# A change to a kernel

A Trainium2 kernel in raw Bass. Each change is traced through the code before it is run; then its result is given, and at the end why.

## The inputs

From the reference program:

~~~python
kernel_name = 'mk_conv_attn_hybrid_d2_conv_nchw512_r4_289ad9'
~~~

The reference program's inputs, by name, type and shape:

~~~text
x: float32 [16, 128, 16, 16]
L0_conv_Wq: float32 [16, 128]
L0_conv_bq: float32 [16]
L0_conv_Wk: float32 [16, 128]
L0_conv_bk: float32 [16]
L0_conv_Wv: float32 [128, 128]
L0_conv_bv: float32 [128]
L0_conv_gamma: float32 [1]
L1_attn_Wq: float32 [128, 128]
L1_attn_Wk: float32 [128, 128]
L1_attn_Wv: float32 [128, 128]
L1_attn_Wo: float32 [128, 128]
L1_ffn_router_w: float32 [128, 8]
L1_ffn_router_b: float32 [8]
L1_ffn_w1: float32 [8, 128, 256]
L1_ffn_b1: float32 [8, 256]
L1_ffn_wg: float32 [8, 256, 256]
L1_ffn_bg: float32 [8, 256]
L1_ffn_wv: float32 [8, 256, 256]
L1_ffn_bv: float32 [8, 256]
L1_ffn_w2: float32 [8, 256, 128]
L1_ffn_b2: float32 [8, 128]
~~~

## The kernel

This version passes the check below. Parts that the changes do not touch are left out, as marked.

~~~python
from contextlib import ExitStack
import concourse.bass as bass
import numpy as np
from concourse import mybir
F32 = mybir.dt.float32
F32R = mybir.dt.float32r
BF16 = mybir.dt.bfloat16
U32 = mybir.dt.uint32
I32 = mybir.dt.int32
ALU = mybir.AluOpType
ACT = mybir.ActivationFunctionType
AX = mybir.AxisListType
B = 16
C = 128
N = 256
P = 128
TPB = N // P
NT = B * TPB
TOK = B * N
KD = 16
H = 8
HD = 16
E = 8
TOP = 2
FF = 256
GN_EPS = 1e-5
LN_EPS = 1e-5
SCALE = 0.25
RING = 3
STACK = 6 * HD
QROWS = STACK + 3
LOADS = 6
PART = 32
ROW = C + 2
PAIR = 2 * P
SLOTS = TOK + PAIR
MAXT = TOK // PAIR
ST = 39
assert ST >= (TOP * TOK + E * (PAIR - 1)) // PAIR
LANES = 12
WORDS = -(-ST // 8)
ROUTE = 22
GN = ((0, 1), (1, 4), (4, 8), (8, B))
RAMP = 4
LAST_GROUP = RAMP + 1
EXPERT_AT = {2: 2, 3: 3, 4: 6, 5: 9, 6: 12, 7: 16}
SPARE = ST - TOP * TOK // PAIR
PADS = E + SPARE
FIRST_COLS = (("gavg", P), ("ident", P), ("wkv", C + KD), ("wq", KD), ("bkv", C + KD), ("bq", 1), ("gamma", 1))
LATER_COLS = (("lower", P), ("awq", C), ("awk", C), ("awv", C), ("awo", 2 * C), ("rw", E), ("rb", E),
              ("target", 2 * NT), ("prefer", E), ("first_slot", E), ("step", MAXT), ("upto", E * E),
              ("tile_no", ST), ("powers", 8))
N_FIRST = sum(n for _, n in FIRST_COLS)
N_COLS = N_FIRST + sum(n for _, n in LATER_COLS)
def need(eng, sem, items, per=1, cap=None):
    v = items * per
    if isinstance(v, int):
        if cap is not None:
            v = min(v, cap * per)
        if v <= 0:
            return
    eng.wait_ge(sem, v)
def done(eng, sem, images, per=1, extra=0):
    v = images * per + extra
    if isinstance(v, int):
        v = min(v, B * per)
        if v <= 0:
            return
    eng.wait_ge(sem, v)
def waits_after(eng, met, waits, most=None):
    values = []
    for _, items, *more in waits:
        per = more[0] if more else 1
        v = items * per + (more[1] if len(more) > 1 else 0)
        if not isinstance(v, int):
            eng.lower_val(v)
# ... lines 77 to 83 left out
def done_after(eng, met, *waits):
    waits_after(eng, met, waits, B)
def need_after(eng, met, *waits):
    waits_after(eng, met, waits)
def part(t, a):
    return t[:, a:6 - a:5 - 2 * a, :]
def halves(t):
    return t[:].rearrange("p (a n) -> p a n", a=2)
def live(b):
    return not isinstance(b, int) or 0 <= b < B
def within(j):
    return not isinstance(j, int) or 0 <= j < ST
def pick(t, i, n=1):
    return t[:, bass.ds(i, n), :].rearrange("p a n -> p (a n)")
def front(b):
    return RAMP <= b < B
def steps(eng, step, last, first=RAMP - 1):
    for t in range(first, last):
        step(t, t % 2)
def expert_words(eng, packed):
    return [eng.value_load(packed[0:1, g:g + 1], min_val=0, max_val=E ** 8 - 1) for g in range(WORDS)]
def expert_of(eng, words, j):
    return eng.snap((words[j // 8] // E ** (j % 8)) % E)
def constants():
    row = np.arange(P)
    pad = np.zeros((PADS + 1, PAIR, ROW), np.float32)
    pad.view(np.uint32)[PADS] = 0x3F803F80
    pad.view(np.uint32)[:PADS, :, C + 1] = TOP * TOK + np.arange(PADS * PAIR).reshape(PADS, PAIR)
    tok = NT * row[:, None, None] + np.arange(NT)[None, None, :] + TOK * np.arange(TOP)[None, :, None]
    tables = {
        "gavg": np.kron(np.eye(P // 4), np.full((4, 4), 0.25)), "ident": np.eye(P),
# ... lines 115 to 120 left out
    tables["target"] = tok.reshape(P, -1).astype(np.uint32).view(np.float32)
    return tables, pad
def hybrid_block(nc, x, cols, w1_t, b1, wg, bg, wv, bv2, w2, b2, pad, out):
    ctx = ExitStack()
    with ctx:
        def sb(name, shape, dt=F32):
            return ctx.enter_context(nc.sbuf_tensor(name, shape, dt))
        def ps(name, shape, dt=F32):
            return ctx.enter_context(nc.psum_tensor(name, shape, dt))
        def sem(name):
            return ctx.enter_context(nc.semaphore(name))
        X = sb("X", [P, B, N])
        T = sb("T", [P, NT, C])
        A = sb("A", [P, E, 2 * FF])
# ... lines 135 to 170 left out
        mparts = [sb(f"mparts{p}", [P, 3, H * TPB], BF16) for p in range(2)]
        mrow = [sb(f"mrow{p}", [3 * H * TPB, P], BF16) for p in range(2)]
        oT = [sb(f"oT{p}", [P, 16, 32]) for p in range(2)]
        rden = [sb(f"rden{p}", [P, 16]) for p in range(2)]
# ... lines 175 to 217 left out
        table_b = sb("table_b", [P, ST], I32)
        qst = sb("qst", [P, RING, H * N], BF16)
        kst = sb("kst", [P, RING, H * N], BF16)
        vring = sb("vring", [P, RING, TPB * C])
        prob = sb("prob", [P, H, TPB, N])
        MX = [ps(f"MX{i}", [P, 2, N]) for i in range(2)]
        EX = [ps(f"EX{i}", [P, 2, N]) for i in range(2)]
        PV = ps("PV", [P, 2, N])
        W = [ps(f"W{i}", [P, 512]) for i in range(3)]
        scr = nc.dram_tensor("qk_parts", (B, 6, P, N), BF16, kind="Internal").ap()
        slots = nc.dram_tensor("slots", (E * SLOTS + SPARE * PAIR, ROW), F32, kind="Internal").ap()
        res = nc.dram_tensor("res", (TOP * TOK + PADS * PAIR, C), F32, kind="Internal").ap()
# ... lines 230 to 246 left out
        def pair_of_rows(t, flat):
            return t[:].rearrange(flat)[:, 0:2 * ROW].rearrange("p (k c) -> p k c", c=ROW)
        xt_more = sb("xt_more", [P, LANES - 6, 2, ROW])
        xt = ([pair_of_rows(t, "p k n -> p (k n)") for t in kvT] + [pair_of_rows(t, "p a r -> p (a r)") for t in oT]
              + [pair_of_rows(t, "p a r -> p (a r)") for t in onrm]
              + [xt_more[:, p] for p in range(LANES - 6)])
        target = [t[:, :, C + 1:C + 2].bitcast(U32) for t in xt]
        xT = [sb(f"xT{p}", [P, PAIR]) for p in range(2)]
        Ae_both = sb("Ae_both", [P, 2, 2 * FF])
        Ae = [Ae_both[:, p, :] for p in range(2)]
        sg = [halves(t) for t in rest]
        gT_both = sb("gT_both", [P, 2, FF // P, PAIR])
        gT = [gT_both[:, p] for p in range(2)]
        yb = [sb(f"yb{p}", [P, 2, C]) for p in range(2)]
        ys = [sb(f"ys{p}", [P, 2, C]) for p in range(4)]
        fold_w = [wgv[:], Ae_both[:], gT_both[:].rearrange("p q k n -> p q (k n)"),
                  xt_more[:].rearrange("p l k c -> p (l k c)")[:, 0:4 * FF].rearrange("p (k n) -> p k n", k=FF // P)]
        fold_w += [X[:, 4 * i:4 * i + 4, :].rearrange("p (k h) n -> p k (h n)", k=FF // P) for i in range(E - 4)]
        fold_1 = [w1s[:]] + [v[:] for v in ys] + [v[:] for v in yb] + [xT[0][:].rearrange("p (k c) -> p k c", c=C)]
        brow = [v[:] for v in rest]
        y0 = X[:].rearrange("p b n -> p (b n)").rearrange("p (t c) -> p t c", c=C)
        spare = prob[:].rearrange("p h k n -> p (h k n)")
        past = spare[:, 0:ST * E].rearrange("p (j e) -> p j e", e=E)
        pastn = spare[:, ST * E:2 * ST * E].rearrange("p (j e) -> p j e", e=E)
        cmp_ = spare[:, 2 * ST * E:2 * ST * E + E * MAXT].rearrange("p (e j) -> p e j", e=E)
        y1 = prob[:].rearrange("p h k n -> p (h k n)").rearrange("p (t c) -> p t c", c=C)
        banks = [t[:].rearrange("p a n -> p (a n)") for t in (*MX, *EX)] + [
            PV[:].rearrange("p a n -> p (a n)"), W[0][:], W[1][:], W[2][:]]
        gate_b = [t[:] for t in EX]
        val_b = [PV[:], W[0][:].rearrange("p (a n) -> p a n", a=2)]
        y_b = [W[1 + p][:, 0:2 * C].rearrange("p (k c) -> p k c", c=C) for p in range(2)]
        fin = [t[:].rearrange("p r n -> p (r n)").bitcast(F32)[:, 0:B // 2 * N].rearrange("p (b n) -> p b n", n=N)
               for t in (qst, kst)]
        names = """one_ld x_ld0 x_ld1 x_ld2 x_ld3 warm_ok f_ld c_ld z_pool z_dve g_bn g_ag g_sq g_m2 g_mm g_all g_sqm g_var
            g_eps g_rstd g_shift idb_ok xn_ok xs_ok kv_mm kv_ok q_mm q_ok vk_mm vk_ok out_mm x1_ok
            t1_mm T_ok bn1 agg1 nm1_ok ve1_ok rs1_ok nb1_ok tn1_ok t2_mm xnT_ok qk_mm hi_ok rest_ok
            mid_ok lo_ok v_mm v_ok vaug_ok parts_st stack_ld mx_mm mx_ok mp0 mr0 mp1 mp2 mT_mm mT_ok
            mrow_ld ex_mm ex_ok pv_mm oT_ok rden_ok onrm_ok ao_ok wo_mm t2_ok bn2 agg2 nm2_ok ve2_ok
            rs2_ok nb2_ok tn2_ok t3_mm x2T_ok rt_mm lg_ok z_cum ones_ok w_ld fold_ld0 fold_ld1 fold_ld2 fold_ld3 fold_ld4 fold_ld5 fold_ld6 fold_ld7 bgv_ld bgvT_mm bgvT_ok
            fold_mm A_ok fbias_mm brow_ok browT_mm bias_ok route lexp_ok rank_mm copy_ok tag_ok gate_ok
            row_st0 row_st1 cend_ok cnt_mm cnt_ok tab tab_ok pad_st pad2_st slot_ld0 slot_ld1
            slot_ld2 slot_ld3 slot_ld4 slot_ld5 slot_ld6 slot_ld7 slot_ld8 slot_ld9 slot_ld10 slot_ld11 xT_mm xT_ok Ae_ok gate_mm val_mm sg_ok gT_ok
            y_mm yb_ok ys_ok b2_ld res_st0 res_st1 res_st2 res_st3 sum fin_mm fin_ok out_st
            y_ld0 y_ld1 y_ld2 y_ld3""".split()
        s = {n: sem(n) for n in names}
        def pad_slots(eng, experts, pad_ok):
            eng.wait_ge(s["cnt_ok"], 1)
            for e in experts:
                n_e = eng.value_load(cnt_i[0:1, e:e + 1], min_val=0, max_val=TOK)
                eng.dma_start(slots[bass.ds(n_e + e * SLOTS, PAIR), :], pad[e]).then_inc(s[pad_ok], 16)
        def rows_sent(eng, b, q):
            if not isinstance(b, int) or b >= 0:
                eng.wait_ge(s[f"row_st{q}"], TOP * TPB * ((b - q) * 8 + 16))
        block = ctx.enter_context(nc.Block())
        @block.sync
        def _(sp):
            def load_images(g):
                lo, hi = GN[g]
                sp.dma_start(X[:, lo:hi, :], x[lo:hi].rearrange("b c n -> c b n")).then_inc(s[f"x_ld{g}"], 16)
            def load_expert(e):
                if e >= 4:
                    sp.wait_ge(s["xn_ok"], 4 * (e - 3))
                    sp.wait_ge(s["xs_ok"], 4 * (e - 3))
                sp.dma_start(fold_1[e], w1_t[e].rearrange("(k f) d -> f k d", f=P)).then_inc(s[f"fold_ld{e}"], 16)
                for n, w in enumerate((wg, wv)):
                    sp.dma_start(fold_w[e][:, :, n * FF:(n + 1) * FF], w[e].rearrange("(k f) n -> f k n", f=P)
                                 ).then_inc(s[f"fold_ld{e}"], 16)
            for g in range(len(GN)):
                load_images(g)
            sp.dma_start(kst[STACK:QROWS, :, :].rearrange("p r n -> p (r n)").bitcast(F32),
                         pad[PADS].rearrange("p c -> (p c)")[0:(QROWS - STACK) * RING * H * N // 2].rearrange(
                             "(p n) -> p n", p=QROWS - STACK)).then_inc(s["one_ld"], 16)
            load_expert(0)
            load_expert(1)
            def step(t, p):
                b, q = t - 4, p
                if live(b):
                    ring = b % RING if isinstance(b, int) else sp.snap(b % RING)
                    done(sp, s["mT_ok"], b + 1)
                    for part in range(3):
                        d = qst[STACK + part:STACK + part + 1, bass.ds(ring, 1), :]
                        sp.dma_start(d.rearrange("p o (r t) -> p (o r) t", t=P),
                                     mrow[q][part * H * TPB:(part + 1) * H * TPB, :]
                                     ).then_inc(s["mrow_ld"], 16)
                b = t - 2
                if live(b):
                    ring = b % RING if isinstance(b, int) else sp.snap(b % RING)
                    done_after(sp, (s["x_ld0"], 16), (s["parts_st"], b + 1, 16),
                               (s["ex_mm"], b - RING + 1, H))
                    src = scr[bass.ds(b, 1)].rearrange("o a (d h) t -> (o a d) h t", h=H)
                    for dst, runs in ((qst, ((0, 3), (0, 2), (0, 1))), (kst, ((3, 6), (4, 6), (5, 6)))):
                        row = 0
                        for lo, hi in runs:
                            n = (hi - lo) * HD
                            sp.dma_start(dst[row:row + n, bass.ds(ring, 1), :].rearrange("p o (h t) -> p (o h) t", h=H),
                                         src[lo * HD:hi * HD]).then_inc(s["stack_ld"], 16)
                            row += n
                b, q = t - 1, 1 - p
                if live(b):
                    done(sp, s["hi_ok"], b + 1)
                    done(sp, s["mid_ok"], b + 1)
                    done(sp, s["lo_ok"], b + 1)
                    sp.dma_start(scr[bass.ds(b, 1)].rearrange("o a p t -> (o p) a t"),
                                 parts[q][:]).then_inc(s["parts_st"], 16)
                for e, at in EXPERT_AT.items():
                    if t == at:
                        load_expert(e)
                if t == RAMP + 1:
                    sp.dma_start(b1c[:], b1.rearrange("e f k -> f e k")).then_inc(s["bgv_ld"], 16)
                    for n, v in enumerate((bg, bv2)):
                        sp.dma_start(bgvr[2 * E * n:2 * E * (n + 1), :], v.rearrange("e (k f) -> (e k) f", f=P)
                                     ).then_inc(s["bgv_ld"], 16)
                if t == RAMP + 4:
                    sp.dma_start(b2s[:], b2.partition_broadcast(P)).then_inc(s["b2_ld"], 16)
                if t == RAMP + 6:
                    sp.dma_start(slots[E * SLOTS:, :].rearrange("(a r) c -> a (r c)", a=P),
                                 pad[E:PADS].rearrange("t p c -> (t p) c").rearrange("(a r) c -> a (r c)", a=P)
                                 ).then_inc(s["pad_st"], 16)
                if t == RAMP:
                    sp.dma_start(w2s[:], w2.rearrange("e (k f) c -> f e k c", f=P)).then_inc(s["w_ld"], 16)
            steps(sp, step, B + 5, 0)
            pad_slots(sp, range(E // 2), "pad_st")
            sp.wait_ge(s["vk_mm"], B)
            sp.wait_ge(s["pad_st"], 16 * (E // 2 + 1))
            sp.wait_ge(s["pad2_st"], 16 * (E // 2))
            for p in range(2):
                sp.wait_ge(s[f"row_st{p}"], 16 * 4 * B // 2)
            sp.wait_ge(s["tab_ok"], 2)
            sp.wait_ge(s["onrm_ok"], B)
            sp.wait_ge(s["ao_ok"], B)
            sp.wait_ge(s["fold_mm"], E)
            sp.wait_ge(s["fbias_mm"], E)
            for j in range(ST):
                if j >= LANES:
                    i = j - LANES
                    sp.wait_ge(s[f"res_st{i % 4}"], 32 * (i // 4 + 1))
                first = sp.value_load(table_b[0:1, j:j + 1], min_val=0, max_val=E * SLOTS + (SPARE - 1) * PAIR)
                sp.dma_start(xt[j % LANES], slots[bass.ds(first, PAIR), :].rearrange("(p k) c -> p k c", k=2)
                             ).then_inc(s[f"slot_ld{j % LANES}"], 16)
            for lane in range(4):
# ... lines 387 to 401 left out
        def _(pool):
# ... lines 403 to 406 left out
            for p in range(2):
                pool.memset(vaug[p][:, :, :, HD:HD + 1], 1.0).then_inc(s["z_pool"], 1)
            def group_roots(lo, hi, again):
                pool.wait_ge(s["g_eps"], again + 1)
                pool.tensor_tensor(grstd[:, lo:hi], gvar[:, lo:hi], neg_half[:, lo:hi],
                                   ALU.pow).then_inc(s["g_rstd"], 1)
            group_roots(*GN[0], 0)
# ... lines 414 to 417 left out
            def scatter_rows(b, q, n):
                done_after(pool, met, (s["route"], b + 1, ROUTE), (s["copy_ok"], b + 1),
                           (s["tag_ok"], b + 1), (s["gate_ok"], b + 1))
                for k in range(TPB):
                    pool.indirect_dma_start(
                        out=slots, out_offset=bass.IndirectOffsetOnAxis(ap=dest[q][:, n, k:k + 1], axis=0),
                        in_=rows[q][:, n, k, :], in_offset=None).then_inc(s[f"row_st{q}"], 16)
            def lo_parts(b, q):
                done(pool, s["mid_ok"], b + 1)
                done(pool, s["parts_st"], b - 1, 16)
                pool.tensor_tensor(part(parts[q], 2), halves(rest[q]), part(parts[q], 1),
                                   ALU.subtract).then_inc(s["lo_ok"], 1)
            def root_of_t(b):
                root(b, b % 2, nm1, ve1, rs1, nb1, "nm1_ok", "ve1_ok", "rs1_ok", "nb1_ok", "tn1_ok")
            def step(t, p):
                o = 1 - p
                b, q = t - 5, o
                if live(b):
                    done(pool, s["rden_ok"], b + 1)
                    done(pool, s["ao_ok"], b - 1)
                    pool.tensor_tensor(onrm[q][:], oT[q][:],
                                       rden[q][:].rearrange("p (a o) -> p a o", o=1).broadcast_to([P, 16, 32]),
                                       ALU.mult).then_inc(s["onrm_ok"], 1)
                if live(t - 7):
                    scatter_rows(t - 7, o, 0)
                if live(t - 1):
                    lo_parts(t - 1, o)
                if live(t - 7):
                    scatter_rows(t - 7, o, 1)
                b, q = t - 3, o
                if live(b):
                    m = mneg[q][:].rearrange("p h k -> p (h k)")
                    done_after(pool, met, (s["mx_ok"], b + 1, H), (s["mT_mm"], b - 1))
                    pool.tensor_scalar(mparts[q][:, 0, :], m, 1.0, 0.0, ALU.mult, ALU.add).then_inc(s["mp0"], 1)
                    done(pool, s["mp0"], b + 1)
                    pool.tensor_tensor(mrest[q][:], m, mparts[q][:, 0, :], ALU.subtract).then_inc(s["mr0"], 1)
                    done_after(pool, met, (s["mr0"], b + 1))
                    pool.tensor_scalar(mparts[q][:, 1, :], mrest[q][:], 1.0, 0.0, ALU.mult,
                                       ALU.add).then_inc(s["mp1"], 1)
                    done(pool, s["mp1"], b + 1)
                    pool.tensor_tensor(mparts[q][:, 2, :], mrest[q][:], mparts[q][:, 1, :],
                                       ALU.subtract).then_inc(s["mp2"], 1)
                if t == LAST_GROUP:
                    group_roots(*GN[3], 3)
                b, q = t, p
                if front(b):
                    root(b, q, nm1, ve1, rs1, nb1, "nm1_ok", "ve1_ok", "rs1_ok", "nb1_ok", "tn1_ok")
                b, q = t - 5, o
                if live(b):
                    root(b, q, nm2, ve2, rs2, nb2, "nm2_ok", "ve2_ok", "rs2_ok", "nb2_ok", "tn2_ok")
            def root(b, q, nm, ve, rs, nb, nm_ok, ve_ok, rs_ok, nb_ok, used):
                done(pool, s[used], b - 1, TPB)
                done(pool, s[ve_ok], b + 1)
                pool.tensor_tensor(rs[q][:], ve[q][:], neg_half[:, 0:TPB], ALU.pow).then_inc(s[rs_ok], 1)
                done(pool, s[nm_ok], b + 1)
                done(pool, s[rs_ok], b + 1)
                pool.tensor_tensor(nb[q][:], nm[q][:], rs[q][:], ALU.mult).then_inc(s[nb_ok], 1)
# ... lines 475 to 483 left out
            for j in range(ST):
                for k in range(2):
                    pool.wait_ge(s["ys_ok"], 2 * j + k + 1)
                    pool.indirect_dma_start(
                        out=res, out_offset=bass.IndirectOffsetOnAxis(ap=target[j % LANES][:, k, :], axis=0),
                        in_=ys[j % 4][:, k, :], in_offset=None).then_inc(s[f"res_st{j % 4}"], 16)
        @block.scalar
        def _(act):
# ... lines 492 to 494 left out
            def head_exp(b, h):
                done(act, s["ex_mm"], b, H, h + 1)
                done(act, s["pv_mm"], b - 1, 2, h // 4 + 1)
                act.activation(prob[:, h, :, :], EX[h % 2][:], ACT.Exp, scale=SCALE).then_inc(s["ex_ok"], 1)
            def norm_x(b, p):
                for g in range(len(GN)):
                    if b == GN[g][0]:
                        act.wait_ge(s["g_shift"], 2 * (g + 1))
                done(act, s["q_mm"], b - 1)
                act.activation(xn[p][:], pick(X, b), ACT.Identity, scale=grstd[:, bass.ds(b, 1)],
                               bias=gshift[:, bass.ds(b, 1)]).then_inc(s["xn_ok"], 1)
            def norm_plus_x(b, p):
                done(act, s["x1_ok"], b - 1)
                act.activation(xs[p][:], pick(X, b), ACT.Identity, scale=grstd1[:, bass.ds(b, 1)],
                               bias=gshift[:, bass.ds(b, 1)]).then_inc(s["xs_ok"], 1)
            def layer_norm(b, q, rs, nb, tn, nb_ok, tn_ok, used):
                done_after(act, (s["c_ld"], 16), (s[nb_ok], b + 1), (s[used], b - 1))
                for k in range(TPB):
                    act.activation(tn[:, k, :], pick(T, TPB * b + k), ACT.Identity, scale=rs[q][:, k:k + 1],
                                   bias=nb[q][:, k:k + 1]).then_inc(s[tn_ok], 1)
            def first_norm(b, q):
                layer_norm(b, q, rs1, nb1, tn1[q], "nb1_ok", "tn1_ok", "t2_mm")
            def normed_columns(b, q):
                done(act, s["t2_mm"], b + 1)
                done(act, s["v_mm"], b - 1)
                act.copy(xnT[q][:], W[0][:, 0:N]).then_inc(s["xnT_ok"], 1)
            def vk_columns(b, q):
                done(act, s["vk_mm"], b + 1)
                done(act, s["out_mm"], b - 1)
                act.activation(vkz[q][0:KD, :], W[1][0:KD, 0:C], ACT.Copy,
                               scale=gamma_c).then_inc(s["vk_ok"], 1)
            def query(b, q, bank):
                done(act, s["q_mm"], b + 1)
                act.activation(qz[q][0:KD, :], bank, ACT.Identity, bias=bq_c).then_inc(s["q_ok"], 1)
            def rows_of_t(b):
                done(act, s["t1_mm"], b + 1)
                act.copy(pick(T, TPB * b, TPB), W[2][:, 0:N]).then_inc(s["T_ok"], 1)
            def hi_parts(b, q):
                done(act, s["qk_mm"], b + 1)
                done(act, s["parts_st"], b - 1, 16)
                act.copy(part(parts[q], 0), halves(W[0])).then_inc(s["hi_ok"], 1)
            def mid_parts(b, q):
                done(act, s["rest_ok"], b + 1)
                act.copy(part(parts[q], 1), halves(rest[q])).then_inc(s["mid_ok"], 1)
            def values(b, bank):
                done(act, s["v_mm"], b + 1)
                done(act, s["vaug_ok"], b - RING + 1)
                act.copy(pick(vring, b % RING), bank).then_inc(s["v_ok"], 1)
            def folded(*experts):
                for e in experts:
                    act.wait_ge(s["fold_mm"], e + 1)
                    act.copy(pick(A, e), MX[e % 2][:].rearrange("p a n -> p (a n)")).then_inc(s["A_ok"], 1)
            def step(t, p):
# ... lines 548 to 575 left out
                if live(b):
                    done(act, s["tn2_ok"], b + 1, TPB)
                    act.copy(rows[q][:, 1, :, 0:C], rows[q][:, 0, :, 0:C]).then_inc(s["copy_ok"], 1)
                    act.copy(rows[q][:, :, :, C + 1].bitcast(U32), tgt[:, :, bass.ds(TPB * b, TPB)]).then_inc(s["tag_ok"], 1)
                if live(t - 1):
                    mid_parts(t - 1, o)
                b, q = t - 4, p
                if live(b):
                    done(act, s["v_ok"], b + 1)
                    done(act, s["pv_mm"], b - 1, 2)
                    act.copy(vaug[q][:, :, :, 0:HD].rearrange("p k h d -> p (k h) d"),
                             pick(vring, b % RING).rearrange("p (r d) -> p r d", d=HD)
                             ).then_inc(s["vaug_ok"], 1)
                if t == B + 3:
                    folded(0, 1)
                if live(t - 1):
                    values(t - 1, W[2][:, 0:N])
                b, q = t - 6, p
                if live(b):
                    done(act, s["route"], b, ROUTE, 1)
                    for k in range(TPB):
                        act.activation(lexp[q][:, k, :], lg[q][:, k, :], ACT.Exp,
                                       bias=lneg[q][:, k, :]).then_inc(s["lexp_ok"], 1)
                if e:
                    for h in range(3):
                        head_exp(t - 4, h)
                if front(t):
                    rows_of_t(t)
                if e:
                    head_exp(t - 4, 3)
                    head_exp(t - 4, 4)
                if e:
                    head_exp(t - 4, 5)
                if t >= RAMP and live(t + 1):
                    norm_x(t + 1, o)
                if e:
                    head_exp(t - 4, 6)
                if e:
                    head_exp(t - 4, 7)
                if t >= RAMP and live(t + 1):
                    norm_plus_x(t + 1, o)
                b, q = t - 3, o
                if live(b):
                    done(act, s["mT_mm"], b + 1)
                    done(act, s["mrow_ld"], b - 1, 48)
                    act.copy(mrow[q][:], W[2][0:3 * H * TPB, 0:P // 2].bitcast(BF16)).then_inc(s["mT_ok"], 1)
                if t == B + 4:
                    folded(4, 5)
                if t == B + 5:
                    folded(6, 7)
            act.wait_ge(s["f_ld"], 16)
            act.dma_start(cs[:, N_FIRST:], cols[:, N_FIRST:]).then_inc(s["c_ld"], 16)
            norm_x(0, 0)
            norm_plus_x(0, 0)
            spare_q, spare_v = EX[0][0:KD, 0, :], PV[:, 0, :]
            query(0, 0, spare_q)
            vk_columns(0, 0)
            rows_of_t(0)
            norm_x(1, 1)
            first_norm(0, 0)
            normed_columns(0, 0)
            query(1, 1, spare_q)
            vk_columns(1, 1)
            norm_plus_x(1, 1)
            hi_parts(0, 0)
            norm_x(2, 0)
            rows_of_t(1)
            mid_parts(0, 0)
            values(0, spare_v)
            norm_plus_x(2, 0)
            query(2, 0, spare_q)
            vk_columns(2, 0)
            norm_x(3, 1)
            rows_of_t(2)
            norm_plus_x(3, 1)
            first_norm(1, 1)
            query(3, 1, spare_q)
            normed_columns(1, 1)
            vk_columns(3, 1)
            hi_parts(1, 1)
            rows_of_t(3)
# ... lines 657 to 661 left out
            words = expert_words(act, packed)
            act.wait_ge(s["lo_ok"], B)
            act.wait_ge(s["fold_mm"], E)
            act.wait_ge(s["fbias_mm"], E)
            act.wait_ge(s["bias_ok"], 2)
            for j in range(-2, ST + 1):
# ... lines 668 to 673 left out
                if within(i):
# ... lines 675 to 677 left out
                    for k in range(2):
                        act.activation(sg[q][:, k, :], gate_b[q][:, k, :], ACT.Silu,
                                       bias=bias[:, bass.ds(e, 1), k:k + 1].rearrange("p o n -> p (o n)")
                                       ).then_inc(s["sg_ok"], 1)
                i, q = j - 1, (j - 1) % 2
# ... lines 683 to 693 left out
        def _(dve):
            for z in (qz[0], qz[1], vkz[0], vkz[1]):
                dve.memset(z[:], 0.0).then_inc(s["z_dve"], 1)
            for z in (cum[1], mask[1]):
                dve.memset(z[:], 0.0).then_inc(s["z_cum"], 1)
            def channel_stats(lo, hi):
                for b in range(lo, hi):
                    for g in range(len(GN)):
                        if b == GN[g][0]:
                            dve.wait_ge(s[f"x_ld{g}"], 16)
                    dve.bn_stats(gstat[:, b, :], X[:, b, :]).then_inc(s["g_bn"], 1)
            def channel_moments(lo, hi, again):
                dve.wait_ge(s["g_bn"], hi)
                for b in range(lo, hi):
                    dve.bn_aggr(gagg[:, b, :], gstat[:, b, :]).then_inc(s["g_ag"], 1)
                dve.wait_ge(s["g_ag"], hi)
                v = slice(lo, hi)
                dve.tensor_tensor(gtmp[:, v], gagg[:, v, 0], gagg[:, v, 0], ALU.mult).then_inc(s["g_sq"], 1)
                dve.wait_ge(s["g_sq"], again + 1)
                dve.tensor_tensor(gagg[:, v, 1], gagg[:, v, 1], gtmp[:, v], ALU.add).then_inc(s["g_m2"], 1)
            def group_variance(lo, hi, again, means=None):
                v = slice(lo, hi)
                if means is None:
                    means = MX[0][:, 0, 2 * lo:2 * hi]
                dve.wait_ge(s["g_mm"], again + 1)
                dve.tensor_copy(gall[:, v, :].rearrange("p b k -> p (b k)"), means).then_inc(s["g_all"], 1)
                dve.wait_ge(s["g_all"], again + 1)
                dve.tensor_tensor(gtmp[:, v], gall[:, v, 0], gall[:, v, 0], ALU.mult).then_inc(s["g_sqm"], 1)
                dve.wait_ge(s["g_sqm"], again + 1)
                dve.tensor_tensor(gvar[:, v], gall[:, v, 1], gtmp[:, v], ALU.subtract).then_inc(s["g_var"], 1)
                dve.wait_ge(s["g_var"], again + 1)
                dve.tensor_scalar(gvar[:, v], gvar[:, v], GN_EPS, None, ALU.add).then_inc(s["g_eps"], 1)
            def group_scales(lo, hi, again):
                v = slice(lo, hi)
                dve.wait_ge(s["g_rstd"], again + 1)
                dve.scalar_tensor_tensor(gshift[:, v], gall[:, v, 0], -1.0, grstd[:, v], ALU.mult,
                                         ALU.mult).then_inc(s["g_shift"], 1)
                dve.tensor_scalar(grstd1[:, v], grstd[:, v], 1.0, None, ALU.add).then_inc(s["g_shift"], 1)
# ... lines 732 to 738 left out
            def over(v, n):
                return v.broadcast_to([P, v.shape[1], n])
            def along(v, k):
                return v.rearrange("p (o n) -> p o n", o=1).broadcast_to([P, k, v.shape[1]])
            def router(b, q):
                n = [0]
                def did(ins):
                    n[0] += 1
                    ins.then_inc(s["route"], 1)
                def wait():
                    done(dve, s["route"], b, ROUTE, n[0])
# ... lines 750 to 806 left out
            def row_max(b, p, c):
                k, pair = c // 4, c % 4
                done(dve, s["mx_mm"], b, H, c + 1)
                if c == 0:
                    done(dve, s["mp2"], b - 1)
                dve.tensor_reduce(mneg[p][:, 2 * pair:2 * pair + 2, k], MX[c % 2][:], AX.X, ALU.max,
                                  negate=True).then_inc(s["mx_ok"], 1)
            def stats(b, q, st, ag, ve, nm, ready, bn, agg, ve_ok, nm_ok, used, route):
                done_after(dve, met, (s[ready], b + 1))
                for k in range(TPB):
                    dve.bn_stats(st[q][:, k, :], pick(T, TPB * b + k)).then_inc(s[bn], 1)
                next(route, None)
                for k in range(TPB):
                    done_after(dve, met, (s[used], b - 1), (s[bn], b, TPB, k + 1))
                    dve.bn_aggr(ag[q][:, k, :], st[q][:, k, :]).then_inc(s[agg], 1)
                next(route, None)
                done(dve, s[agg], b + 1, TPB)
                dve.tensor_scalar(ve[q][:], ag[q][:, :, 1], LN_EPS, None, ALU.add).then_inc(s[ve_ok], 1)
                dve.tensor_scalar(nm[q][:], ag[q][:, :, 0], -1.0, None, ALU.mult).then_inc(s[nm_ok], 1)
            def key_values(b, q):
                done(dve, s["kv_mm"], b + 1)
                done(dve, s["vk_mm"], b - 1)
                dve.tensor_tensor(kvT[q][:], W[1][:, 0:TPB * (C + KD)].rearrange("p (k n) -> p k n", k=TPB),
                                  bkv_b.rearrange("p (o n) -> p o n", o=1).broadcast_to([P, TPB, C + KD]),
                                  ALU.add).then_inc(s["kv_ok"], 1)
            def first_sum(b, q):
                done(dve, s["out_mm"], b + 1)
                done(dve, s["xs_ok"], b + 1)
                done(dve, s["t1_mm"], b - 1)
                dve.tensor_tensor(x1[q][:], W[1][:, 0:N], xs[q][:], ALU.add).then_inc(s["x1_ok"], 1)
            def first_stats(b, q, route):
                stats(b, q, st1, ag1, ve1, nm1, "T_ok", "bn1", "agg1", "ve1_ok", "nm1_ok", "nb1_ok", route)
            def remainder(b, q):
                done(dve, s["hi_ok"], b + 1)
                done(dve, s["lo_ok"], b - 1)
                dve.tensor_tensor(halves(rest[q]), halves(W[0]), part(parts[q], 0),
                                  ALU.subtract).then_inc(s["rest_ok"], 1)
            def bias_rows(i):
                dve.wait_ge(s["lo_ok"], B)
                dve.wait_ge(s["fbias_mm"], 4 * i + 4)
                dve.tensor_copy(brow[i], EX[i][:].rearrange("p a n -> p (a n)")).then_inc(s["brow_ok"], 1)
            def bias_columns(i):
                dve.wait_ge(s["browT_mm"], i + 1)
                v = EX[i][:].rearrange("p a n -> p (a n)").rearrange("p (e m r) -> p e m r", e=E // 2, r=32)
                dve.tensor_tensor(bias[:, 4 * i:4 * i + 4, :].rearrange("p e (n k) -> p e n k", n=2),
                                  v[:, :, :, 0].rearrange("p e (n k) -> p e n k", n=2),
                                  bgv[:, 4 * i:4 * i + 4], ALU.add).then_inc(s["bias_ok"], 1)
            def step(t, p):
                o = 1 - p
                m = live(t - 3)
                def row_maxima(*cs):
                    if m:
                        for c in cs:
                            row_max(t - 3, o, c)
# ... lines 861 to 866 left out
                if live(b):
# ... lines 868 to 871 left out
                    done(dve, s["oT_ok"], b + 1)
                    dve.reciprocal(rden[q][:], oT[q][:, :, HD]).then_inc(s["rden_ok"], 1)
                if t == B + 3:
                    dve.wait_ge(s["bgvT_mm"], 1)
# ... lines 876 to 889 left out
                if live(b):
# ... lines 891 to 894 left out
                    route = router(b, q)
                else:
                    route = iter(())
                def maximum(c):
                    next(route, None)
                    row_maxima(c)
                    next(route, None)
# ... lines 902 to 927 left out
                if t in (LAST_GROUP - 2, LAST_GROUP - 1):
                    lo, hi = GN[3]
                    channel_stats(*((lo, (lo + hi) // 2), ((lo + hi) // 2, hi))[t - LAST_GROUP + 2])
                if t == LAST_GROUP - 1:
                    channel_moments(*GN[3], 3)
# ... lines 933 to 962 left out
            def tab(ins):
                n_tab[0] += 1
                ins.then_inc(s["tab"], 1)
                dve.wait_ge(s["tab"], n_tab[0])
# ... lines 967 to 970 left out
            dve.tensor_copy(cnt_i[:], cnt[:]).then_inc(s["cnt_ok"], 1)
            tab(dve.tensor_tensor(cmp_, cnt[:].rearrange("p (e o) -> p e o", o=1).broadcast_to([P, E, MAXT]),
                                  along(slot_step, E), ALU.is_gt))
            tab(dve.tensor_reduce(tiles_e[:], cmp_, AX.X, ALU.add))
            tab(dve.tensor_tensor(upto[:], along(tiles_e[:], E), upto_c.rearrange("p (a b) -> p a b", a=E),
                                  ALU.mult))
            tab(dve.tensor_reduce(ends[:], upto[:], AX.X, ALU.add))
            tab(dve.tensor_tensor(past, tile_no.rearrange("p (j o) -> p j o", o=1).broadcast_to([P, ST, E]),
                                  along(ends[:], ST), ALU.is_ge))
            tab(dve.tensor_reduce(te[:], past, AX.X, ALU.add))
# ... lines 981 to 997 left out
            for j in range(-2, ST + 1):
# ... lines 999 to 1003 left out
                if within(i):
                    e = expert_of(dve, words, i)
                    need(dve, s["y_mm"], i - 1)
                    dve.wait_ge(s["val_mm"], i + 1)
                    for k in range(2):
                        dve.wait_ge(s["sg_ok"], 2 * i + k + 1)
                        dve.scalar_tensor_tensor(gT[q][:, k, :], val_b[q][:, k, :],
                                                 bias[:, bass.ds(e, 1), 2 + k:3 + k].rearrange("p o n -> p (o n)"),
                                                 sg[q][:, k, :], ALU.add, ALU.mult).then_inc(s["gT_ok"], 1)
                i, q = j - 1, (j - 1) % 2
                if within(i):
                    e = expert_of(dve, words, i)
                    need(dve, s["ys_ok"], i - 1, 2)
                    dve.wait_ge(s["y_mm"], i + 1)
                    dve.tensor_tensor(yb[q][:], y_b[q], b2s[:, bass.ds(e, 1), :].broadcast_to([P, 2, C]),
                                      ALU.add).then_inc(s["yb_ok"], 1)
            for g in range(8):
                if g % 2 == 0:
                    dve.wait_ge(s[f"y_ld{g // 2}"], 32)
                v = slice(g * (NT // 8), (g + 1) * (NT // 8))
                dve.tensor_tensor(y0[:, v, :], y0[:, v, :], y1[:, v, :], ALU.add).then_inc(s["sum"], 1)
        @block.tensor
        def _(pe):
            def group_means(lo, hi, again, means=None):
                pe.wait_ge(s["g_m2"], again + 1)
                if means is None:
                    means = MX[0][:, 0, 2 * lo:2 * hi]
                pe.matmul(means, gavg, gagg[:, lo:hi, :].rearrange("p b k -> p (b k)"),
                          start=True, stop=True).then_inc(s["g_mm"], 1)
            pe.wait_ge(s["f_ld"], 16)
            group_means(*GN[0], 0)
            pe.wait_ge(s["z_dve"], 4)
            def stack(t, b, h, lo=0, n=N, rows=STACK):
                v = t[0:rows, bass.ds(b % RING, 1), h * N + lo:h * N + lo + n]
                return v.rearrange("p o n -> p (o n)")
            def max_scores(b, c):
                k, pair = c // 4, c % 4
                if c == 0:
                    done(pe, s["stack_ld"], b + 1, 16 * LOADS)
                done(pe, s["mx_ok"], b, H, c - 1)
                if b == 0 and c == 0:
                    pe.wait_ge(s["g_all"], 3)
                for u in range(2):
                    h = 2 * pair + u
                    mm = pe.matmul(MX[c % 2][:, u, :], stack(qst, b, h, k * P, P), stack(kst, b, h),
                                   start=True, stop=True)
                mm.then_inc(s["mx_mm"], 1)
            def exp_scores(b, h):
                if h == 0:
                    done(pe, s["mrow_ld"], b + 1, 48)
                done(pe, s["ex_ok"], b, H, h - 1)
                for k in range(TPB):
                    mm = pe.matmul(EX[h % 2][:, k, :], stack(kst, b, h, k * P, P, QROWS),
                                   stack(qst, b, h, rows=QROWS), start=True, stop=True)
                mm.then_inc(s["ex_mm"], 1)
            def weigh(b, q, g):
                if g == 0:
                    done(pe, s["vaug_ok"], b + 1)
                    done(pe, s["oT_ok"], b)
                done(pe, s["ex_ok"], b, H, 4 * g + 4)
                for k in range(TPB):
                    for j in range(4):
                        mm = pe.matmul(PV[32 * j:32 * j + 32, g, :], vaug[q][:, k, 4 * g + j, :],
                                       prob[:, 4 * g + j, k, :], start=(k == 0), stop=(k == TPB - 1))
                mm.then_inc(s["pv_mm"], 1)
            def key_values(b, q):
                done(pe, s["xn_ok"], b + 1)
                done(pe, s["x1_ok"], b)
                for k in range(TPB):
                    mm = pe.matmul(W[1][:, k * (C + KD):(k + 1) * (C + KD)], xn[q][:, k * P:(k + 1) * P],
                                   wkv, start=True, stop=True)
                mm.then_inc(s["kv_mm"], 1)
            def query(b, q, bank):
                if b < RAMP:
                    done(pe, s["q_ok"], b)
                pe.matmul(bank, wq, xn[q][:], start=True, stop=True).then_inc(s["q_mm"], 1)
            def value_by_key(b, q):
                done(pe, s["kv_ok"], b + 1)
                for k in range(TPB):
                    mm = pe.matmul(W[1][0:KD, 0:C], kvT[q][:, k, C:C + KD], kvT[q][:, k, 0:C],
                                   start=(k == 0), stop=(k == TPB - 1))
                mm.then_inc(s["vk_mm"], 1)
            def conv_output(b, q):
                done(pe, s["vk_ok"], b + 1)
                done(pe, s["q_ok"], b + 1)
                pe.matmul(W[1][:, 0:N], vkz[q][:], qz[q][:], start=True, stop=True).then_inc(s["out_mm"], 1)
            def rows_of_t(b, q):
                done(pe, s["x1_ok"], b + 1)
                if b < RAMP:
                    done(pe, s["T_ok"], b)
                for k in range(TPB):
                    mm = pe.transpose(W[2][:, k * P:(k + 1) * P], x1[q][:, k * P:(k + 1) * P], ident)
                mm.then_inc(s["t1_mm"], 1)
            def normed_columns(b, q):
                done(pe, s["tn1_ok"], b + 1, TPB)
                for k in range(TPB):
                    mm = pe.transpose(W[0][:, k * P:(k + 1) * P], tn1[q][:, k, :], ident)
                mm.then_inc(s["t2_mm"], 1)
            def query_keys(b, q):
                done(pe, s["xnT_ok"], b + 1)
                pe.matmul(W[0][:, 0:N], awq, xnT[q][:], start=True, stop=True)
                pe.matmul(W[0][:, N:2 * N], awk, xnT[q][:], start=True, stop=True).then_inc(s["qk_mm"], 1)
            def values(b, q, bank):
                if b < RAMP:
                    done(pe, s["v_ok"], b)
                for k in range(TPB):
                    mm = pe.matmul(bank[:, k * C:(k + 1) * C], xnT[q][:, k * P:(k + 1) * P], awv,
                                   start=True, stop=True)
                mm.then_inc(s["v_mm"], 1)
            def fold(e, k):
                if k == 0:
                    pe.wait_ge(s[f"fold_ld{e}"], 48)
                    pe.wait_ge(s["mx_ok"], B * H)
                    need(pe, s["A_ok"], e - 1)
                    if e == 1:
                        pe.wait_ge(s["bgvT_ok"], 1)
                mm = pe.matmul(MX[e % 2][:].rearrange("p a n -> p (a n)"), fold_1[e][:, k, :], fold_w[e][:, k, :],
                               start=(k == 0), stop=(k == FF // P - 1))
                if k == FF // P - 1:
                    mm.then_inc(s["fold_mm"], 1)
            def fold_whole(*experts):
                for e in experts:
                    for k in range(FF // P):
                        fold(e, k)
            def fold_bias(*experts):
                for e in experts:
                    pe.wait_ge(s[f"fold_ld{e}"], 48)
                    pe.wait_ge(s["ex_ok"], B * H)
                    i, at = e // 4, e % 4 * P
                    for k in range(FF // P):
                        for n in range(4):
                            mm = pe.matmul(EX[i][32 * n:32 * n + 32].rearrange("p a n -> p (a n)")[:, at:at + P],
                                           b1c[:, e, k:k + 1].broadcast_to([P, 32]),
                                           fold_w[e][:, k, n * P:(n + 1) * P],
                                           start=(k == 0), stop=(k == FF // P - 1))
                    mm.then_inc(s["fbias_mm"], 1)
            def bias_to_columns(i):
                pe.wait_ge(s["brow_ok"], i + 1)
                for n in range(4):
                    mm = pe.transpose(EX[i][:].rearrange("p a n -> p (a n)")[:, n * P:(n + 1) * P],
                                      brow[i][:, n * P:(n + 1) * P], ident)
                mm.then_inc(s["browT_mm"], 1)
            def step(t, p):
                o = 1 - p
                def maxima(*cs):
                    if live(t - 3):
                        for c in cs:
                            max_scores(t - 3, c)
                def exps(*hs):
                    if live(t - 4):
                        for h in hs:
                            exp_scores(t - 4, h)
# ... lines 1156 to 1164 left out
                if live(b):
                    done_after(pe, (s["c_ld"], 16), (s["mp2"], b + 1), (s["T_ok"], t), (s["v_ok"], t - 1))
                    pe.transpose(W[2][0:3 * H * TPB, 0:P // 2].bitcast(BF16),
                                 mparts[q][:].rearrange("p a r -> p (a r)"), idb[:]).then_inc(s["mT_mm"], 1)
                b, q = t - 7, o
                if live(b):
                    done(pe, s["route"], b, ROUTE, ROUTE - 4)
                    done(pe, s["T_ok"], t)
                    done(pe, s["mT_ok"], t - 3)
                    pe.matmul(W[2][:, 0:TPB * E], tri[:], mask[q][:].rearrange("p k e -> p (k e)"),
                              start=True, stop=False)
# ... lines 1176 to 1189 left out
                if live(b):
                    done(pe, s["tn2_ok"], b + 1, TPB)
                    done(pe, s["T_ok"], t)
                    done(pe, s["mT_ok"], t - 3)
                    done(pe, s["route"], t - 7, ROUTE, ROUTE - 3)
                    for k in range(TPB):
                        mm = pe.transpose(W[2][:, k * P:(k + 1) * P], rows2[q][:, k, :], ident)
                    mm.then_inc(s["t3_mm"], 1)
                if t == B + 3:
                    pe.wait_ge(s["bgv_ld"], 48)
                    pe.wait_ge(s["mx_ok"], B * H)
                    pe.transpose(MX[1][:, 0, 0:4 * E], bgvr[:], ident[0:4 * E, 0:4 * E]).then_inc(s["bgvT_mm"], 1)
                    fold_whole(0)
                if live(t - 1):
                    query_keys(t - 1, o)
                if front(t):
                    done(pe, s["x2T_ok"], t - 5)
                    done(pe, s["T_ok"], t)
                    done(pe, s["mT_ok"], t - 3)
                    query(t, p, W[2][0:KD, 0:N])
                if t == LAST_GROUP:
# ... lines 1211 to 1353 left out
def kernel(**inputs):
# ... lines 1355 to 1358 left out
    def by_head(w):
        return w.T.reshape(C, H, HD).transpose(0, 2, 1).reshape(C, C)
# ... lines 1361 to 1379 left out
    for name, v in arrays.items():
        arrays[name] = v = np.ascontiguousarray(v)
        aps[name] = nc.dram_tensor(f"in_{name}", v.shape, mybir.dt.from_np(v.dtype), kind="ExternalInput").ap()
    out = nc.dram_tensor("out_0_dram", (B, C, N), F32, kind="ExternalOutput").ap()
# ... lines 1384 to 1387 left out
~~~

## The check

Each version is built for the chip and then run in the instruction-level simulator with its race detector on. The run must end, and the outputs must be finite and agree with the reference within bounds. A version can fail by a data race, a semaphore race, a deadlock, NaN or inf, wrong values, a read of memory that it has not written, or a refusal by the build. The simulator fills memory that was never written with NaN and refuses most reads of bytes that still belong to an earlier tile. The race detector takes semaphore waits and drains, with what follows from them, as order. Queue order serves between TensorE's matmuls and transposes, except in the row-tile case below; on another engine it does not order a compute instruction's write after an earlier compute instruction's read, whatever the distance. It also counts as data races, when nothing orders them, two engines on one PSUM bank and 32-partition quadrant, reads included; two matmuls from different row tiles of one tiling mode into one bank and quadrant; and two Pool instructions in which different Q7 cores both read or both write the same 16 partitions, the cores being counted from each operand's start partition. A wait on an engine's compute instruction covers its earlier compute instructions. Most reads of SBUF or PSUM bytes last written under another tensor's name are refused, padding included.

## Change 1, to the kernel above

~~~diff
--- before.py
+++ after.py
@@ -29,7 +29,7 @@
 RING = 3
 STACK = 6 * HD
 QROWS = STACK + 3
-LOADS = 6
+LOADS = 4
 PART = 32
 ROW = C + 2
 PAIR = 2 * P
@@ -323,24 +323,22 @@
                 if live(b):
                     ring = b % RING if isinstance(b, int) else sp.snap(b % RING)
                     done(sp, s["mT_ok"], b + 1)
-                    for part in range(3):
-                        d = qst[STACK + part:STACK + part + 1, bass.ds(ring, 1), :]
-                        sp.dma_start(d.rearrange("p o (r t) -> p (o r) t", t=P),
-                                     mrow[q][part * H * TPB:(part + 1) * H * TPB, :]
-                                     ).then_inc(s["mrow_ld"], 16)
+                    sp.dma_start(qst[STACK:QROWS, bass.ds(ring, 1), :].rearrange("a o (r t) -> a (o r) t", t=P),
+                                 mrow[q][:].rearrange("(a r) t -> a r t", a=3)).then_inc(s["mrow_ld"], 16)
                 b = t - 2
                 if live(b):
                     ring = b % RING if isinstance(b, int) else sp.snap(b % RING)
                     done_after(sp, (s["x_ld0"], 16), (s["parts_st"], b + 1, 16),
                                (s["ex_mm"], b - RING + 1, H))
-                    src = scr[bass.ds(b, 1)].rearrange("o a (d h) t -> (o a d) h t", h=H)
-                    for dst, runs in ((qst, ((0, 3), (0, 2), (0, 1))), (kst, ((3, 6), (4, 6), (5, 6)))):
-                        row = 0
-                        for lo, hi in runs:
-                            n = (hi - lo) * HD
-                            sp.dma_start(dst[row:row + n, bass.ds(ring, 1), :].rearrange("p o (h t) -> p (o h) t", h=H),
-                                         src[lo * HD:hi * HD]).then_inc(s["stack_ld"], 16)
-                            row += n
+                    src = scr[b].rearrange("a (d h) t -> a d (h t)", h=H)
+                    half = 4 * HD
+                    for dst, first, again, last in ((qst, src[0:2], 0, src[0:3:2]), (kst, src[4:6], 1, src[3:6:2])):
+                        to = dst[0:half, ring, :].rearrange("(r a d) n -> r a d n", r=2, d=HD)
+                        v = (first.rearrange("a d (o n) -> o a d n", o=1) if again == 0
+                             else first.rearrange("a (o d) n -> a o d n", o=1))
+                        sp.dma_start(to, v.broadcast_to([2, 2, HD, H * N])).then_inc(s["stack_ld"], 16)
+                        sp.dma_start(dst[half:STACK, ring, :].rearrange("(a d) n -> a d n", d=HD), last
+                                     ).then_inc(s["stack_ld"], 16)
                 b, q = t - 1, 1 - p
                 if live(b):
                     done(sp, s["hi_ok"], b + 1)
@@ -617,7 +615,7 @@
                 b, q = t - 3, o
                 if live(b):
                     done(act, s["mT_mm"], b + 1)
-                    done(act, s["mrow_ld"], b - 1, 48)
+                    done(act, s["mrow_ld"], b - 1, 16)
                     act.copy(mrow[q][:], W[2][0:3 * H * TPB, 0:P // 2].bitcast(BF16)).then_inc(s["mT_ok"], 1)
                 if t == B + 4:
                     folded(4, 5)
@@ -1050,7 +1048,7 @@
                 mm.then_inc(s["mx_mm"], 1)
             def exp_scores(b, h):
                 if h == 0:
-                    done(pe, s["mrow_ld"], b + 1, 48)
+                    done(pe, s["mrow_ld"], b + 1, 16)
                 done(pe, s["ex_ok"], b, H, h - 1)
                 for k in range(TPB):
                     mm = pe.matmul(EX[h % 2][:, k, :], stack(kst, b, h, k * P, P, QROWS),
~~~

### Trace

1. The diff, hunk by hunk.
- `LOADS = 6` becomes `4`. It scales PE's wait on `stack_ld`.
- The three `mrow_ld` DMAs per image become one, from all 48 rows of `mrow[q]` into `qst[STACK:QROWS, ring, :]`.
- The six stack DMAs become four. Two of them broadcast a DRAM source, and `src` is now `scr[b]` viewed as `a d (h t)`.
- ACT's wait on `mrow_ld` changes its per-image unit from 48 to 16.
- PE's wait in `exp_scores` changes likewise.

2. Which part is which? `part(t, a)` is `t[:, a:6 - a:5 - 2 * a, :]`. For a=0 it selects indices 0 and 5, for a=1 indices 1 and 4, for a=2 indices 2 and 3. The first of each pair is the query half and the second the key half. Query hi, mid and lo are therefore 0, 1 and 2; key hi, mid and lo are 5, 4 and 3.

3. Old row blocks of 16: qst holds 0,1,2,0,1,0 and kst holds 3,4,5,4,5,5. The products are 0·3, 1·4, 2·5, 0·4, 1·5 and 0·5.

4. New qst rows 0..63: `to` is `(r a d) n` with r=2, a=2, d=16. `first` is `src[0:2]`, and `o=1` in front is broadcast over r. The blocks are 0,1,0,1. Rows 64..95 take `src[0:3:2]`, which is parts 0 and 2. So qst is 0,1,0,1,0,2.

5. New kst: `first` is `src[4:6]`, and with `again` = 1 the size-1 dim stands second, so each part repeats. The blocks are 4,4,5,5. The last DMA takes `src[3:6:2]`, which is 3 and 5. The pairs are 0·4, 1·4, 0·5, 1·5, 0·3 and 2·5. These are the same six products in another order. The contraction sums all 96 rows, so only fp32 summation order differs, and both `max_scores` and `exp_scores` read the same layout.

6. Do row contents agree within a block? The old `src` split `(d h) t` with head inside d and moved `(h t)` per d. The new one flattens `(h t)`, with stride H·N = 2048 per d, and `dst[..., ring, :]` is 2048 wide. Row d receives the same 2048 values. Shapes are [2,2,16,2048] on both sides of the first DMA, and [2,16,2048] on both sides of the last.

7. Row coverage: 64 rows from the first DMA and 32 from the second give `STACK` = 96. Rows 96..98 of kst are the ones written once under `one_ld`; the new DMAs stop at 95. Rows 96..98 of qst come from the `mrow` DMA. No row is left unwritten.

8. The `mrow` DMA: the source `(a r) t` with a=3 is [3,16,128], where row 16a+r is part a, head/half index r. The destination is partition 96+a, column r·128+t. The old loop sent `mrow[q][part * 16 : ...]` to row `STACK + part`, so the placement is the same. The 16-bit dtype is BF16 on both sides; no cast is made.

9. Do partition splits break addressing? The Trainium skill's DMA page says that an SBUF-side pattern whose non-leading dim steps whole partitions builds and is mis-addressed by the chip. `to` has r stepping 32 rows, a 16 and d 1; `(a d) n` has 16 and 1; the `mrow` source has 16 and 1. Each split is contiguous: 32 = 2·16, 16 = 16·1. As a set each folds exactly to one leading dim of 64, 32 or 48 partitions at step one row, unlike the page's `(k p) f -> p k f`, which reorders. Whether the builder folds them before lowering is not printed. Unfolded, step a would be 16·6144 elements within one partition, far past the tensor's row. This remains open and is the main risk.

10. Dimension count: the kst source is [part, 2], [0, 2], [2048, 16], [1, 2048], and the zero step prevents folding, so four dims remain. The qst source folds a and d (part stride 32768 = 16·2048) to three. The Trainium skill gives no dim limit for a plain DMA. A repeat in the source is allowed by the DMA page; each destination element is named once.

11. Counts. Each image now posts 4·16 = 64 on `stack_ld`, and PE waits `16 * LOADS` per image: b=0 needs 64, b=7 needs 512, b=15 needs 1024. For `mrow_ld`, one DMA gives 16 per image: PE waits 16(b+1), that is 16, 128 and 256. ACT waits 16(b-1): nothing for b=0 and b=1, 96 for b=7, 224 for b=15. All are reachable, and no printed wait keeps the old 48 or 6 units for these two.

12. Could a later `mrow` DMA meet PE's wait early? DMA b+1 needs `mT_ok` at b+2. ACT makes that copy in step t=b+4 after `head_exp(b, ...)`, which waits for `ex_mm` of image b, which PE posts after its own `mrow_ld` wait for b. So DMA b+1 follows that wait. ACT's own wait for b follows `head_exp(b-1)`, which already implies 16b.

13. Could loads for b+1 add to `stack_ld` before PE passes its wait for b? SP issues them after `parts_st` for b+1 and `ex_mm` for b-2; neither printed wait lies behind `max_scores(b, 0)`. The order of the waits and issues there is unaltered; the number of equal increments shrinks. How the detector orders increments on one queue is not printed.

14. Ring reuse: loads into slot b%3 still wait `(s["ex_mm"], b - RING + 1, H)`, so image b-3's `exp_scores` is complete; its `max_scores` came earlier on PE. DMA `mrow` into that slot comes after `mT_ok` of b, which follows `max_scores` of b through `mx_ok` and the `mparts`, and that follows the same load. The scr read waits for 16(b+1) of `parts_st`, as before.

15. Names: `half`, `first`, `again`, `last`, `to` and `v` are local to `step`. b and ring are plain ints, since `steps` is a Python range. The left-out parts of `waits_after` and the kernel builder are not judged.

16. Weighing: algebra, counts, coverage and reuse close. The riskiest new access is the split of SBUF partitions in `to`, with the kst four-dim broadcast next; `(r a d)` being contiguous is what lets it denote the same 64 rows. If it is not folded, the first met fault would be a refusal or a stray access. The forecast leans to a pass, with clear doubt.

Verdict before the run: it passes the check (chance of passing: 57 in 100).

### Result

The version was refused by the build.

~~~text
AssertionError: Cannot rearrange SBTensorHandle or PSumTensorHandle across different partitions
  line 301, in hybrid_block: @block.sync
  line 365, in _: steps(sp, step, B + 5, 0)
  line 102, in steps: step(t, t % 2)
  line 336, in step: to = dst[0:half, ring, :].rearrange("(r a d) n -> r a d n", r=2, d=HD)
~~~

## Why change 1 failed

Another version passed the same check. Against the failing version (the hunks that bear on the fault; 2 others are left out):

~~~diff
--- before.py
+++ after.py
@@ -29,7 +29,7 @@
 RING = 3
 STACK = 6 * HD
 QROWS = STACK + 3
-LOADS = 4
+LOADS = 5
 PART = 32
 ROW = C + 2
 PAIR = 2 * P
@@ -323,8 +323,7 @@
                 if live(b):
                     ring = b % RING if isinstance(b, int) else sp.snap(b % RING)
                     done(sp, s["mT_ok"], b + 1)
-                    sp.dma_start(qst[STACK:QROWS, bass.ds(ring, 1), :].rearrange("a o (r t) -> a (o r) t", t=P),
-                                 mrow[q][:].rearrange("(a r) t -> a r t", a=3)).then_inc(s["mrow_ld"], 16)
+                    sp.dma_start(qst[STACK:QROWS, ring, :].rearrange("a (r t) -> a r t", t=P), mrow[q][:]).then_inc(s["mrow_ld"], 16)
                 b = t - 2
                 if live(b):
                     ring = b % RING if isinstance(b, int) else sp.snap(b % RING)
@@ -332,13 +331,12 @@
                                (s["ex_mm"], b - RING + 1, H))
                     src = scr[b].rearrange("a (d h) t -> a d (h t)", h=H)
                     half = 4 * HD
-                    for dst, first, again, last in ((qst, src[0:2], 0, src[0:3:2]), (kst, src[4:6], 1, src[3:6:2])):
-                        to = dst[0:half, ring, :].rearrange("(r a d) n -> r a d n", r=2, d=HD)
-                        v = (first.rearrange("a d (o n) -> o a d n", o=1) if again == 0
-                             else first.rearrange("a (o d) n -> a o d n", o=1))
-                        sp.dma_start(to, v.broadcast_to([2, 2, HD, H * N])).then_inc(s["stack_ld"], 16)
-                        sp.dma_start(dst[half:STACK, ring, :].rearrange("(a d) n -> a d n", d=HD), last
-                                     ).then_inc(s["stack_ld"], 16)
+                    def twice(v):
+                        return v.rearrange("(o a) d n -> o (a d) n", o=1).broadcast_to([2, v.shape[0] * HD, H * N])
+                    for dst, lo, hi, v in ((qst, 0, half, twice(src[0:2])), (qst, half, STACK, src[0:3:2]),
+                                           (kst, 0, half // 2, twice(src[4:5])), (kst, half // 2, half, twice(src[5:6])),
+                                           (kst, half, STACK, src[3:6:2])):
+                        sp.dma_start(dst[lo:hi, ring, :], v).then_inc(s[f"stack_ld{b % 2}"], 16)
                 b, q = t - 1, 1 - p
                 if live(b):
                     done(sp, s["hi_ok"], b + 1)
~~~

The message settles the rule: the builder will not rearrange an SBUF tensor "across different partitions". The refused line is `to = dst[0:half, ring, :].rearrange("(r a d) n -> r a d n", r=2, d=HD)`. With `half = 4 * HD` it splits 64 partitions into r=2, a=2, d=16, so two later dims would step whole partitions. The refusal comes in the rearrange itself, before `sp.dma_start` is called. SP's `step` meets it at t=2, where b = t - 2 = 0 and the slice of `qst` is taken.

Two more places split partitions in the same way: `dst[half:STACK, ring, :].rearrange("(a d) n -> a d n", d=HD)`, and `mrow[q][:].rearrange("(a r) t -> a r t", a=3)`, first reached at t=4. The build stopped before either, so their refusal is likely but not run.

The passing version cures the fault. It writes plain slices, `sp.dma_start(dst[lo:hi, ring, :], v)`, and leaves the regrouping to the DRAM view through `twice(src[0:2])`. The kst half, whose source had four dims, becomes two DMAs of 32 rows each, which makes five loads and `LOADS = 5`. The `mrow` source becomes `mrow[q][:]`, and only the free dim of the `qst` destination is still split. The DMA page's advice for such blocking is the same: separate DMAs, or the DRAM side.

On a chip. The build refuses this version, so no program exists and nothing reaches a chip.

The trace in hindsight. Step 9 found the right expression and called it the main risk, but left it open. It argued that `(r a d)` is contiguous and "folds exactly to one leading dim", and left the folding to the builder. The check looks at the rearrange call, so a later folding cannot help. Step 16 named a refusal or a stray access there as the first fault if the split is not folded, yet forecast a pass.

The printed passing code gave a hint: its rearranges of on-chip tensors keep `p` whole or merge it with a size-1 dim, as in `"p o (h t) -> (p o) h t"`, while splits such as `"(a r) c -> a (r c)"` stand on DRAM views. The DMA page's row on non-leading dims that step whole partitions carries no exception for contiguous splits.

Step 10 closed the four-dim kst source on the lack of a stated limit, and step 13 closed on the issue order being unaltered; both remain not run. The counts in step 11 (64, 512, 1024; 16, 128, 256; 96, 224) and the six products of step 5 recount correctly.

To carry over. When a change merges DMAs by regrouping rows, check whether each rearrange splits the partition dim of an SBUF tensor. This builder refuses such a split even where it is contiguous, so the partition dim of the SBUF side stays whole, and the regrouping goes into separate DMAs, onto the DRAM view or into the free dim.
